# A change to a kernel

A Trainium2 kernel in Tile for eight cores. Each change is traced through the code before it is run; then its result is given, and at the end why.

## The inputs

From the reference program:

~~~python
kernel_name = 'mk_flamingo_gated_d1_seqx_r8_f01f62'
~~~

The reference program's inputs, by name, type and shape, before any split over the cores:

~~~text
x: bfloat16 [4, 256, 256]
fside_BxS2xS2_0: bfloat16 [4, 256, 256]
ctx_1024: bfloat16 [4, 256, 128]
g_xattn: bfloat16 [1]
g_ffn: bfloat16 [1]
L0_ffn_expert_wealth: bfloat16 [8]
L0_ffn_conf_W: bfloat16 [8, 256]
L0_ffn_conf_b: bfloat16 [8]
L0_ffn_base_gate: bfloat16 [256, 896]
L0_ffn_base_up: bfloat16 [256, 896]
L0_ffn_base_down: bfloat16 [896, 256]
L0_ffn_gate_A: bfloat16 [8, 256, 64]
L0_ffn_gate_B: bfloat16 [8, 64, 896]
L0_ffn_up_A: bfloat16 [8, 256, 64]
L0_ffn_up_B: bfloat16 [8, 64, 896]
L0_ffn_down_A: bfloat16 [8, 896, 64]
L0_ffn_down_B: bfloat16 [8, 64, 256]
~~~

## The kernel

This version passes the check below.

~~~python
import concourse.bass as bass
import concourse.tile as tile
from concourse import dve_ops, mybir
F32 = mybir.dt.float32
BF16 = mybir.dt.bfloat16
U32 = mybir.dt.uint32
ALU = mybir.AluOpType
ACTF = mybir.ActivationFunctionType
AX = mybir.AxisListType
EPS = 1e-6
LN_EPS = 1e-5
QMAX = 127.0
MAGIC = 12582912.0
SCALING = 0.25
NG = 4
GROUP = [list(range(8))]
def input_shard_spec():
    pair = ("core_a", "core_b")
    return {
        "x": (pair, None, None),
        "fside_BxS2xS2_0": (pair, None, None),
        "ctx_1024": (pair, None, None),
    }
def kernel(tc, ins, outs):
    nc = tc.nc
    with tc.tile_pool(name="sb", bufs=1) as sb, tc.tile_pool(
        name="ps", bufs=1, space=bass.MemoryType.PSUM
    ) as ps:
        every = sb.tile([128, 8, 256], BF16, name="every")
        mine = sb.tile([128, 256], BF16, name="mine")
        idf = sb.tile([128, 128], F32, name="idf")
        nc.gpsimd.memset(idf[:], 1.0)
        nc.gpsimd.affine_select(idf[:], idf[:], [[1, 128]], ALU.is_equal, 0.0, base=0, channel_multiplier=-1)
        with tc.collective(replica_groups=GROUP, shared_outs=[every[:]], sems=1) as cc:
            with tc.manual_schedule():
                body(tc, nc, ins, sb, ps, idf, mine)
            (recv,) = cc.sems
            inc = cc.remote_dma_broadcast_einops(every[:], mine[:], remote_sem=recv, repeat="R p f -> S p R f")
            cc.wait_inc(recv, inc, acquire=[every[:]])
        nc.sync.dma_start(out=outs[0][:].rearrange("b (h p) d -> p (b h) d", p=128), in_=every[:])
def body(tc, nc, ins, sb, ps, idf, mine):
    V, S, G, T, D = nc.vector, nc.scalar, nc.gpsimd, nc.tensor, nc.sync
    x = ins["x"][0]
    n = [0]
    def t(shape, dt=F32, name=None):
        n[0] += 1
        nm = name or f"t{n[0]}"
        return sb.tile(shape, dt, name=nm, tag=nm)
    nb = [0]
    def bank(shape, dt=F32, tag=None):
        n[0] += 1
        nb[0] += 1
        tag = tag or "b"
        return ps.tile(shape, dt, name=f"p{n[0]}", tag=tag, bufs=NG if tag == "g" else 8 - NG)
    xt = t([128, 2, 256], BF16, "xt")
    D.dma_start(out=xt[:], in_=x.rearrange("(j p) d -> p j d", p=128))
    wt = t([128, 2, 256], BF16, "wt")
    S.dma_start(out=wt[:], in_=ins["fside_BxS2xS2_0"][0].rearrange("(j p) d -> p j d", p=128))
    dwt = t([128, 2, 128], BF16, "dwt")
    S.dma_start(out=dwt[:], in_=ins["ctx_1024"][0].rearrange("(j p) d -> p j d", p=128))
    S.preload_act_table(ACTF.Silu)
    def load(name, shape, src):
        o = t(shape, BF16, name)
        D.dma_start(out=o[:], in_=src)
        return o
    cw = load("cw", [8, 256], ins["L0_ffn_conf_W"][:, :])
    gg = t([128, 2], BF16, "gg")
    D.dma_start(out=gg[:, 0:1], in_=ins["g_xattn"][:].partition_broadcast(128))
    D.dma_start(out=gg[:, 1:2], in_=ins["g_ffn"][:].partition_broadcast(128))
    bg = load("bg", [128, 2, 896], ins["L0_ffn_base_gate"][:].rearrange("(p k) i -> p k i", k=2))
    cb = load("cb", [128, 8], ins["L0_ffn_conf_b"][:].partition_broadcast(128))
    wea = load("wea", [128, 8], ins["L0_ffn_expert_wealth"][:].partition_broadcast(128))
    ga = t([128, 2, 8, 64], BF16, "ga")
    ua = t([128, 2, 8, 64], BF16, "ua")
    for o, nm in ((ga, "L0_ffn_gate_A"), (ua, "L0_ffn_up_A")):
        for k in range(2):
            D.dma_start(out=o[:, k], in_=ins[nm][:].rearrange("e (p k) r -> k p e r", k=2)[k])
    half = D.partition_id() % 2
    xo = load("xo", [128, 256], x[bass.ds(half * 128, 128), :])
    bu = load("bu", [128, 2, 896], ins["L0_ffn_base_up"][:].rearrange("(p k) i -> p k i", k=2))
    gb = load("gb", [128, 4, 896], ins["L0_ffn_gate_B"][:].flatten().rearrange("(j p i) -> p j i", p=128, i=896))
    ub = load("ub", [128, 4, 896], ins["L0_ffn_up_B"][:].flatten().rearrange("(j p i) -> p j i", p=128, i=896))
    da = t([128, 7, 8, 64], BF16, "da")
    for c in range(7):
        D.dma_start(out=da[:, c], in_=ins["L0_ffn_down_A"][:].rearrange("e (p c) r -> c p e r", c=7)[c])
    bd = load("bd", [128, 7, 256], ins["L0_ffn_base_down"][:].rearrange("(p c) h -> p c h", c=7))
    db = load("db", [128, 4, 256], ins["L0_ffn_down_B"][:].flatten().rearrange("(j p h) -> p j h", p=128, h=256))
    magic = t([128, 2], F32, "magic")
    V.memset(magic[:, 0:1], MAGIC)
    V.memset(magic[:, 1:2], -MAGIC)
    wu = t([128, 512], BF16, "wu")
    V.memset(wu[:], 1.0)
    nhalf = t([128, 1], F32, "nhalf")
    V.memset(nhalf[:], -0.5)
    vhalf = V.partition_id() % 2
    ones = t([128, 128], F32, "ones")
    V.memset(ones[:], 1.0)
    ecol = t([128, 4], F32, "ecol")
    G.iota(ecol[0:64, :], [[2, 4]], base=0, channel_multiplier=0, allow_small_or_imprecise_dtypes=True)
    G.iota(ecol[64:128, :], [[2, 4]], base=1, channel_multiplier=0, allow_small_or_imprecise_dtypes=True)
    idb = t([128, 128], BF16, "idb")
    V.tensor_copy(idb[:], idf[:])
    primed = []
    def prime():
        g = bank([128, 2, 2, 128], tag="g")
        primed.append(g)
        T.matmul(g[:].rearrange("p c s k -> p (c s k)"), lhsT=wu[:, 0:128], rhs=wu[:], start=True, stop=True)
    def warm(k):
        for _ in range(k):
            T.matmul(primed[-1][:, 0, 0], lhsT=wu[:, 0:128], rhs=wu[:, 0:128], start=False, stop=True, skip_group_check=True)
    def tr(o, i):
        T.transpose(o, i, (idf if i.dtype == F32 else idb)[: i.shape[0], : i.shape[0]])
    def row(o, col):
        T.transpose(o, col.broadcast_to([128, 128]), idf[:])
    def pow_nhalf(o, i):
        G.tensor_tensor(o, i, nhalf[:], ALU.pow)
    def absmax(o, i):
        V.tensor_reduce(o, i, AX.X, ALU.max, apply_absolute_value=True)
    def ln_stats(src, nt):
        st, mv, ve, rstd = t([128, nt, 6]), t([128, nt, 2]), t([128, nt]), t([128, nt])
        for j in range(nt):
            V.bn_stats(st[:, j, :], src[:, j, :])
        for j in range(nt):
            V.bn_aggr(mv[:, j, :], st[:, j, :])
        for j in range(nt):
            V.tensor_scalar(ve[:, j : j + 1], mv[:, j, 1:2], LN_EPS, None, ALU.add)
            pow_nhalf(rstd[:, j : j + 1], ve[:, j : j + 1])
        return mv, rstd
    prime()
    mv1, rstd1 = ln_stats(xt, 2)
    wTp = bank([128, 2, 256], BF16, tag="g")
    warm(15)
    for c in range(2):
        for j in range(2):
            tr(wTp[:, c, j * 128 : (j + 1) * 128], wt[:, j, c * 128 : (c + 1) * 128])
    dTp = bank([128, 256], BF16, tag="g")
    warm(3)
    for j in range(2):
        tr(dTp[:, j * 128 : (j + 1) * 128], dwt[:, j, :])
    cwp = bank([128, 2, 8], BF16, tag="g")
    for k in range(2):
        T.transpose(cwp[:, k, :], cw[:, k::2], idb[:8, :8])
    wa = t([128, 2, 256], BF16)
    S.activation(wa[:], wt[:], ACTF.Abs)
    da_ = t([128, 2, 128], BF16)
    S.activation(da_[:], dwt[:], ACTF.Abs)
    wT2 = t([128, 256], BF16)
    S.activation(wT2[:], dTp[:], ACTF.Copy)
    aw1, aw2 = t([128, 2]), t([128, 1])
    xn, xna = t([128, 2, 256]), t([128, 2, 256])
    xTp = [bank([128, 256]) for _ in range(2)]
    warm(8)
    for j in range(2):
        absmax(aw1[:, j : j + 1], wTp[:, j, :])
        V.tensor_scalar(xn[:, j, :], xt[:, j, :], mv1[:, j, 0:1], rstd1[:, j : j + 1], ALU.subtract, ALU.mult)
        for c in range(2):
            tr(xTp[c][:, j * 128 : (j + 1) * 128], xn[:, j, c * 128 : (c + 1) * 128])
    S.activation(xna[:, 0, :], xn[:, 0, :], ACTF.Abs)
    wT1 = t([128, 2, 256], BF16)
    S.activation(wT1[:], wTp[:], ACTF.Copy)
    S.activation(xna[:, 1, :], xn[:, 1, :], ACTF.Abs)
    def recip_floor(aw, kc):
        raw, L = t([128, kc]), t([128, kc])
        V.tensor_scalar(raw[:], aw[:], EPS, None, ALU.max)
        V.reciprocal(raw[:], raw[:])
        V.tensor_scalar(L[:], raw[:], EPS, 1e-12, ALU.mult, ALU.max)
        return raw, L
    def ratio(o, ax, raw, L):
        V.scalar_tensor_tensor(o, ax, raw, L, ALU.mult, ALU.max)
    raw1, L1 = recip_floor(aw1, 2)
    ax1, r1, inv1, s1 = t([128, 2]), t([128, 2]), t([128, 2]), t([128, 2])
    for c in range(2):
        cs = slice(c, c + 1)
        absmax(ax1[:, cs], xTp[c][:])
        ratio(r1[:, cs], ax1[:, cs], raw1[:, cs], L1[:, cs])
        pow_nhalf(inv1[:, cs], r1[:, cs])
    tg = t([128, 2])
    S.activation(tg[:], gg[:], ACTF.Tanh)
    xsT, wsT = t([128, 2, 256]), t([128, 2, 256])
    invb, sbk = bank([128, 256]), bank([128, 256])
    warm(20)
    for c in range(2):
        cs = slice(c, c + 1)
        row(invb[:, c * 128 : (c + 1) * 128], inv1[:, cs])
        V.tensor_tensor(s1[:, cs], r1[:, cs], inv1[:, cs], ALU.mult)
        S.activation(xsT[:, c, :], xTp[c][:], ACTF.Copy, scale=inv1[:, cs])
        row(sbk[:, c * 128 : (c + 1) * 128], s1[:, cs])
        S.activation(wsT[:, c, :], wT1[:, c, :], ACTF.Copy, scale=s1[:, cs])
        if c == 0:
            absmax(aw2[:], wT2[:])
    def row_scale(o, mag, rows):
        V.tensor_tensor_reduce(t([128, mag.shape[-1]])[:], mag, rows, 1.0 / QMAX, EPS / QMAX, ALU.mult, ALU.max, o)
    def quant(o, v, rows):
        V.custom_op(dve_ops.TENSOR_MUL_SAT, out=o, in0=v, in1=rows, s0=QMAX, s1=-QMAX)
    def rnd(o, v, eng=V):
        eng.tensor_scalar(o, v, MAGIC, MAGIC, ALU.add, ALU.subtract)
    xsc, rx1, wsc, rw1 = t([128, 2]), t([128, 2]), t([128, 2]), t([128, 2])
    for j in range(2):
        row_scale(xsc[:, j : j + 1], xna[:, j, :], invb[:])
    row_scale(wsc[:, 0:1], wa[:, 0, :], sbk[:])
    V.reciprocal(rx1[:], xsc[:])
    row_scale(wsc[:, 1:2], wa[:, 1, :], sbk[:])
    V.reciprocal(rw1[:], wsc[:])
    rxb, rwb, xsp = bank([128, 256]), bank([128, 256]), bank([128, 256])
    warm(10)
    for b, col in ((rxb, rx1), (rwb, rw1), (xsp, xsc)):
        for j in range(2):
            row(b[:, j * 128 : (j + 1) * 128], col[:, j : j + 1])
    xsb = t([128, 256])
    S.activation(xsb[:], xsp[:], ACTF.Copy)
    qx, qw = t([128, 2, 256]), t([128, 2, 256])
    xq, wq = t([128, 2, 256], BF16), t([128, 2, 256], BF16)
    for c in range(2):
        quant(qx[:, c, :], xsT[:, c, :], rxb[:])
    rnd(xq[:, 0, :], qx[:, 0, :], G)
    S.activation(qx[:, 1, :], qx[:, 1, :], ACTF.Identity, bias=magic[:, 0:1])
    S.activation(xq[:, 1, :], qx[:, 1, :], ACTF.Identity, bias=magic[:, 1:2])
    for c in range(2):
        quant(qw[:, c, :], wsT[:, c, :], rwb[:])
    for c in range(2):
        rnd(wq[:, c, :], qw[:, c, :])
    raw2, L2 = recip_floor(aw2, 1)
    cwT = t([128, 2, 8], F32, "cwT")
    V.tensor_copy(cwT[:], cwp[:])
    hwea = t([128, 8])
    V.tensor_scalar(hwea[:], wea[:], 0.5, None, ALU.mult)
    htg = t([128, 1])
    V.tensor_scalar(htg[:], tg[:, 1:2], 0.5, None, ALU.mult)
    hp = [bank([128, 256]) for _ in range(2)]
    warm(12)
    for m in range(2):
        for c in range(2):
            T.matmul(hp[m][:], lhsT=wq[:, c, m * 128 : (m + 1) * 128], rhs=xq[:, c, :], start=(c == 0), stop=(c == 1))
    csp = bank([128, 8])
    for k in range(2):
        T.matmul(csp[:], lhsT=ones[:], rhs=cwT[:, k, :], start=(k == 0), stop=(k == 1))
    csum = t([128, 8])
    S.activation(csum[:], csp[:], ACTF.Copy)
    gs, us, sg, a = t([128, 256]), t([128, 256]), t([128, 256]), t([128, 256])
    V.scalar_tensor_tensor(gs[:], hp[0][:], wsc[:, 0:1], xsb[:], ALU.mult, ALU.mult)
    S.activation(sg[:], gs[:], ACTF.Silu)
    V.scalar_tensor_tensor(us[:], hp[1][:], wsc[:, 1:2], xsb[:], ALU.mult, ALU.mult)
    for k, off in ((0, vhalf * 128), (1, 128 - vhalf * 128)):
        V.tensor_tensor(a[:, k * 128 : (k + 1) * 128], sg[:, bass.ds(off, 128)], us[:, bass.ds(off, 128)], ALU.mult)
    ax2, r2, inv2, s2 = t([128, 1]), t([128, 1]), t([128, 1]), t([128, 1])
    absmax(ax2[:], a[:])
    ratio(r2[:], ax2[:], raw2[:], L2[:])
    pow_nhalf(inv2[:], r2[:])
    aTp = bank([128, 128])
    warm(18)
    tr(aTp[:], a[:, 0:128])
    warm(14)
    aTa = t([128, 128])
    S.activation(aTa[:], aTp[:], ACTF.Abs)
    asT, dsT = t([128, 128]), t([128, 256])
    V.tensor_tensor(s2[:], r2[:], inv2[:], ALU.mult)
    inv2b, s2b = bank([128, 128]), bank([128, 128])
    row(inv2b[:], inv2[:])
    warm(1)
    row(s2b[:], s2[:])
    S.activation(asT[:], a[:, 0:128], ACTF.Copy, scale=inv2[:])
    S.activation(dsT[:], wT2[:], ACTF.Copy, scale=s2[:])
    asc, ra, dsc, rd = t([128, 1]), t([128, 1]), t([128, 2]), t([128, 2])
    row_scale(asc[:], aTa[:], inv2b[:])
    row_scale(dsc[:, 0:1], da_[:, 0, :], s2b[:])
    V.reciprocal(ra[:], asc[:])
    row_scale(dsc[:, 1:2], da_[:, 1, :], s2b[:])
    V.reciprocal(rd[:], dsc[:])
    cs2 = t([128, 1])
    V.tensor_tensor(cs2[:], asc[:], tg[:, 0:1], ALU.mult)
    rab, rdb, dsp = bank([128, 128]), bank([128, 256]), bank([128, 256])
    warm(8)
    row(rab[:], ra[:])
    warm(4)
    for b, col in ((rdb, rd), (dsp, dsc)):
        for j in range(2):
            row(b[:, j * 128 : (j + 1) * 128], col[:, j : j + 1])
    dsb = t([128, 256])
    S.activation(dsb[:], dsp[:], ACTF.Copy, scale=cs2[:])
    aqf, dqf = t([128, 128]), t([128, 256])
    aq, dq = t([128, 128], BF16), t([128, 256], BF16)
    quant(aqf[:], asT[:], rab[:])
    rnd(aq[:], aqf[:])
    for j in range(2):
        quant(dqf[:, j * 128 : (j + 1) * 128], dsT[:, j * 128 : (j + 1) * 128], rdb[:, j * 128 : (j + 1) * 128])
    rnd(dq[:], dqf[:])
    op = bank([128, 256])
    warm(6)
    T.matmul(op[:], lhsT=aq[:], rhs=dq[:], start=True, stop=True)
    x1 = t([128, 1, 256])
    V.tensor_tensor(x1[:, 0, :], op[:], dsb[:], ALU.mult)
    V.tensor_tensor(x1[:, 0, :], x1[:, 0, :], xo[:], ALU.add)
    for _ in range(NG):
        prime()
    banks = primed[-NG:]
    mv2, rstd2 = ln_stats(x1, 1)
    x1p = bank([128, 2, 128], tag="b")
    for k in range(2):
        tr(x1p[:, k, :], x1[:, 0, k::2])
    warm(8)
    x1T = t([128, 2, 128])
    S.activation(x1T[:], x1p[:], ACTF.Copy)
    cp = bank([128, 8], tag="b")
    for k in range(2):
        T.matmul(cp[:], lhsT=x1T[:, k, :], rhs=cwT[:, k, :], start=(k == 0), stop=(k == 1))
    zb = t([128, 8])
    xn2 = t([128, 256], BF16)
    V.tensor_scalar(xn2[:], x1[:, 0, :], mv2[:, 0, 0:1], rstd2[:], ALU.subtract, ALU.mult)
    V.scalar_tensor_tensor(zb[:], csum[:], mv2[:, 0, 0:1], cp[:], ALU.mult, ALU.subtract, reverse1=True)
    V.scalar_tensor_tensor(zb[:], zb[:], rstd2[:], cb[:], ALU.mult, ALU.add)
    x2p = bank([128, 2, 128], BF16, tag="b")
    warm(2)
    for k in range(2):
        tr(x2p[:, k, :], xn2[:, k::2])
    x2T = t([128, 2, 128], BF16)
    S.activation(x2T[:], x2p[:], ACTF.Copy)
    th = t([128, 8])
    S.activation(th[:], zb[:], ACTF.Tanh, scale=0.5)
    bids = t([128, 8])
    V.scalar_tensor_tensor(bids[:], th[:], 1.0, hwea[:], ALU.add, ALU.mult)
    m8, i8, idx = t([128, 8]), t([128, 8], U32), t([128, 2])
    V.max(m8[:], bids[:])
    V.max_index(i8[:], m8[:], bids[:])
    df, rw = t([128, 2]), t([128, 2])
    V.tensor_tensor(df[:, 0:1], m8[:, 0:1], m8[:, 1:2], ALU.subtract)
    V.tensor_tensor(df[:, 1:2], m8[:, 1:2], m8[:, 0:1], ALU.subtract)
    V.tensor_copy(idx[:], i8[:, 0:2])
    S.activation(rw[:], df[:], ACTF.Tanh, scale=0.5)
    V.tensor_scalar(rw[:], rw[:], 1.0, htg[:], ALU.add, ALU.mult)
    zT = []
    def zproj(A):
        zp = bank([128, 4, 128], tag="b")
        for j in range(4):
            for k in range(2):
                T.matmul(zp[:, j, :], lhsT=A[:, k, 2 * j : 2 * j + 2, :].rearrange("p e r -> p (e r)"), rhs=x2T[:, k, :], start=(j == 0 and k == 0), stop=(j == 3 and k == 1), skip_group_check=True)
        z = t([128, 4, 128], BF16)
        S.activation(z[:], zp[:], ACTF.Copy, scale=SCALING)
        zT.append(z)
    warm(4)
    zproj(ga)
    zproj(ua)
    ixp = bank([128, 256], tag="b")
    for s in range(2):
        row(ixp[:, s * 128 : (s + 1) * 128], idx[:, s : s + 1])
    ixr = t([128, 256], BF16)
    V.tensor_copy(ixr[:], ixp[:])
    mb = t([128, 4, 2, 128], BF16)
    for j in range(4):
        V.tensor_scalar(mb[:, j].rearrange("p s k -> p (s k)"), ixr[:], ecol[:, j : j + 1], None, ALU.is_equal)
    G.tensor_scalar(db[:], db[:], SCALING, None, ALU.mult)
    zm = [t([128, 4, 2, 128], BF16) for _ in range(2)]
    for m in range(2):
        V.tensor_tensor(zm[m][:], mb[:], zT[m][:].unsqueeze(2).broadcast_to([128, 4, 2, 128]), ALU.mult)
    wp = bank([128, 256], tag="b")
    for s in range(2):
        row(wp[:, s * 128 : (s + 1) * 128], rw[:, s : s + 1])
    wB = t([128, 2, 128], BF16)
    S.activation(wB[:], wp[:].rearrange("p (s k) -> p s k", s=2), ACTF.Copy)
    st = []
    for c in range(7):
        if c % 2 == 0:
            st.append(bank([128, 2, 2, 128], tag="b"))
        for m, B in enumerate((bg, bu)):
            for k in range(2):
                T.matmul(st[-1][:, c % 2, m], lhsT=B[:, k, c::7], rhs=x2T[:, k, :], start=(c % 2 == 0 and m == 0 and k == 0), stop=((c % 2 == 1 or c == 6) and m == 1 and k == 1), skip_group_check=True)
    pairs = [(0, 1), (2, 3), (4, 5), (6,)]
    gu, hw, hsum = [], {}, {}
    def seed(p):
        two = []
        for m in range(2):
            b = banks[2 * p + m] if 2 * p + m < NG else bank([128, 2, 2, 128], tag="g")
            k = len(pairs[p])
            S.activation(b[:, 0:k], st[p][:, 0:k, m].unsqueeze(2).broadcast_to([128, k, 2, 128]), ACTF.Copy)
            two.append(b)
        gu.append(two)
    def lora(p):
        k = len(pairs[p])
        for m, B in enumerate((gb, ub)):
            for i, c in enumerate(pairs[p]):
                for j in range(4):
                    T.matmul(gu[p][m][:, i], lhsT=B[:, j, c::7], rhs=zm[m][:, j], start=False, stop=(i == k - 1 and j == 3), skip_group_check=True)
        sl, uw, h = (t([128, k, 2, 128], BF16) for _ in range(3))
        hs = t([128, k, 128], BF16)
        S.activation(sl[:], gu[p][0][:, 0:k], ACTF.Silu)
        V.tensor_tensor(uw[:], gu[p][1][:, 0:k], wB[:].unsqueeze(1).broadcast_to([128, k, 2, 128]), ALU.mult)
        V.tensor_tensor(h[:], uw[:], sl[:], ALU.mult)
        V.tensor_tensor(hs[:], h[:, :, 0, :], h[:, :, 1, :], ALU.add)
        for i, c in enumerate(pairs[p]):
            hw[c] = h[:, i]
            hsum[c] = hs[:, i]
    def down(c, q):
        for j in (2 * q, 2 * q + 1):
            T.matmul(tp[q][:, j % 2, :], lhsT=da[:, c, 2 * j : 2 * j + 2, :].rearrange("p e r -> p (e r)"), rhs=hw[c], start=(c == 0 and j % 2 == 0), stop=(c == 6 and j % 2 == 1), skip_group_check=True)
    def base(c):
        T.matmul(yp[:], lhsT=hsum[c], rhs=bd[:, c, :], start=(c == 0), stop=False, skip_group_check=True)
    tm = t([128, 4, 256], BF16)
    def tmask(j):
        V.tensor_tensor(tm[:, j, :], tp[j // 2][:, j % 2, :], mb[:, j].rearrange("p s k -> p (s k)"), ALU.mult)
    seed(0)
    seed(1)
    lora(0)
    seed(2)
    lora(1)
    seed(3)
    lora(2)
    yp = bank([128, 256], tag="b")
    tp = [bank([128, 2, 256], tag="b") for _ in range(2)]
    for c in range(2):
        down(c, 0)
        down(c, 1)
    lora(3)
    for c in range(2, 4):
        down(c, 0)
        down(c, 1)
    for c in (4, 5, 6):
        down(c, 0)
    tmask(0)
    tmask(1)
    for c in (4, 5, 6):
        down(c, 1)
    tmask(2)
    tmask(3)
    for c in range(7):
        base(c)
    for j in range(4):
        for s in range(2):
            T.matmul(yp[:], lhsT=tm[:, j, s * 128 : (s + 1) * 128], rhs=db[:, j, :], start=False, stop=(j == 3 and s == 1), skip_group_check=True)
    V.tensor_tensor(mine[:], yp[:], x1[:, 0, :], ALU.add)
~~~

## The check

Each version is built for the chip and then run in the instruction-level simulator with its race detector on. The run must end, and the outputs must be finite and agree with the reference within bounds. A version can fail by a data race, a semaphore race, a deadlock, NaN or inf, wrong values, a read of memory that it has not written, or a refusal by the build. The simulator fills memory that was never written with NaN and refuses most reads of bytes that still belong to an earlier tile. Tile gives a tile its slot at its first write; tiles of one tag take their slots in the order in which the code first writes them, while other ready work may be reordered; a deadlock over slots is found when the kernel is built. The race detector takes semaphore waits and drains, with what follows from them, as order. Queue order serves between TensorE's matmuls and transposes, except in the row-tile case below; on another engine it does not order a compute instruction's write after an earlier compute instruction's read, whatever the distance. It also counts as data races, when nothing orders them, two engines on one PSUM bank and 32-partition quadrant, reads included; two matmuls from different row tiles of one tiling mode into one bank and quadrant; and two Pool instructions in which different Q7 cores both read or both write the same 16 partitions, the cores being counted from each operand's start partition. A wait on an engine's compute instruction covers its earlier compute instructions. Most reads of SBUF or PSUM bytes last written under another tensor's name are refused, padding included.

## Change 1, to the kernel above

~~~diff
--- before.py
+++ after.py
@@ -1,6 +1,7 @@
 import concourse.bass as bass
 import concourse.tile as tile
 from concourse import dve_ops, mybir
+from concourse.replica_groups import CoreAddress, get_dma_mask_from_physical, logical_to_physical_core_id
 F32 = mybir.dt.float32
 BF16 = mybir.dt.bfloat16
 U32 = mybir.dt.uint32
@@ -35,9 +36,22 @@
             with tc.manual_schedule():
                 body(tc, nc, ins, sb, ps, idf, mine)
             (recv,) = cc.sems
-            inc = cc.remote_dma_broadcast_einops(every[:], mine[:], remote_sem=recv, repeat="R p f -> S p R f")
-            cc.wait_inc(recv, inc, acquire=[every[:]])
-        nc.sync.dma_start(out=outs[0][:].rearrange("b (h p) d -> p (b h) d", p=128), in_=every[:])
+            to_rank0(tc, cc, recv, every, mine)
+        rows = outs[0][:].rearrange("b (h p) d -> p (b h) d", p=128)
+        nc.scalar.dma_start(out=rows[:, 0], in_=mine[:])
+        nc.sync.dma_start(out=rows[:, 1:8], in_=every[:, 1:8])
+def to_rank0(tc, cc, recv, every, mine):
+    for arm in tc.SwitchCoreId([mybir.EngineType.Pool]):
+        chip = arm.logical - arm.logical % 8
+        phys = [logical_to_physical_core_id(chip + k, arm.node_id_4) for k in range(8)]
+        masks = [get_dma_mask_from_physical(p, phys[0]) for p in phys]
+        rank = arm.logical % 8
+        if rank == 0:
+            cc.wait_entry_barrier(synchronizes=[every[:]])
+            cc.wait_inc(recv, sum(m.bit_count() for m in masks[1:]), acquire=[every[:]])
+        else:
+            to = CoreAddress.from_physical(phys[0])
+            cc.remote_dma(every[:, rank], mine[:], remote_sem=recv, pid=to.pnc, routing_id=to.rid, dma_engine_mask=masks[rank])
 def body(tc, nc, ins, sb, ps, idf, mine):
     V, S, G, T, D = nc.vector, nc.scalar, nc.gpsimd, nc.tensor, nc.sync
     x = ins["x"][0]
~~~

### Trace

1. The diff in order.
 - Import hunk: adds `CoreAddress`, `get_dma_mask_from_physical`, `logical_to_physical_core_id`. No memory is touched.
 - Collective hunk: drops `remote_dma_broadcast_einops` and the wait that every core ran; calls `to_rank0`. Touches `recv`, `every` [128, 8, 256] BF16 and `mine` [128, 256] BF16.
 - Output hunk: one DMA of `every[:]` becomes two, `rows[:, 0]` from `mine[:]` on the ACT queue and `rows[:, 1:8]` from `every[:, 1:8]` on the SP queue.
 - New `to_rank0`: a switch over cores on Pool. Rank 0 waits on the entry barrier and on `recv`; ranks 1 to 7 each issue one `remote_dma` into `every[:, rank]`.

2. Shapes of the output DMAs. `rows` is `"b (h p) d -> p (b h) d"` with p=128, which the passing code pairs with `every[:]`, so its middle dim is 8. `rows[:, 0]` is [128, 256], as is `mine[:]`. `rows[:, 1:8]` is [128, 7, 256], as is `every[:, 1:8]`. The two DRAM ranges are disjoint, so the two queues do not overlap in their writes. All dtypes are those of the tiles the passing code moved, and plain DMAs from ACT and SP are legal. These shapes fit.

3. Rank arithmetic. `chip = arm.logical - arm.logical % 8`, so for logical ids 0 to 7 `chip` is 0 and `phys` has 8 entries. Rank 1 sends into slot `every[:, 1]`, rank 4 into `every[:, 4]`, rank 7 into `every[:, 7]`. Each slot is 256 BF16, 512 bytes per partition. The seven slots 1 to 7 are disjoint and slot 0 gets nothing. On rank 0 slot 0 is not read, since `rows[:, 0]` takes `mine`. Rank r's block going to slot r agrees with the order `"R p f -> S p R f"` of the old broadcast.

4. The count on `recv`. Could rank 0 pass early or never? It waits for `sum(m.bit_count() for m in masks[1:])`. Each sender uses `dma_engine_mask=masks[rank]`, and the term for that rank is the bit count of the same mask, computed from the same pair `p, phys[0]`. For example, if every mask had 8 bits the sum would be 56 and seven senders would give 56. This requires one increment per engine of the mask. The Trainium skill's DMA page says each participating engine posts a strongly ordered +1 after its own data, which is in keeping with that; the accounting of `remote_dma` itself is not printed. The total is awaited, not a partial value, so many senders sharing one semaphore is not an early pass here: no increment beyond that sum is due in this exchange. No mismatch can be shown.

5. The entry barrier. Could a sender write into rank 0 before it is ready? `cc.wait_entry_barrier(synchronizes=[every[:]])` stands in rank 0's arm only, and the other arm goes straight to `remote_dma`. Whether `remote_dma` waits for the barrier itself is not printed. On the local side nothing earlier reads or writes `every`: it is allocated first, in a pool with `bufs=1`, under its own name, and `body` is never given it. So no local access of rank 0 stands before the arriving bytes for them to collide with. The order remains partly on unseen lines, and no failure follows from the printed ones.

6. Readiness of `mine`. The last line of `body` writes it: `V.tensor_tensor(mine[:], yp[:], x1[:, 0, :], ALU.add)`. The senders name `mine[:]` as source in `remote_dma`, and `rows[:, 0]` names it too. Tile derives these two read-after-write edges from the named operands. Two reads of one tile by two DMAs need no order between themselves. On rank 0 `mine` is read only by the local output DMA. This access closes on the VectorE write.

7. Who writes `every[:, 1:8]` on each core before `nc.sync.dma_start(out=rows[:, 1:8], in_=every[:, 1:8])`? That line stands outside the switch, so all eight cores run it.
 - Rank 0: slots 1 to 7 come from the seven senders, and `acquire=[every[:]]` follows the wait. Written.
 - Rank 1: its arm has one line that names `every`, the `remote_dma`, whose destination address is `CoreAddress.from_physical(phys[0])`. The bytes land in rank 0's SBUF. No other rank addresses rank 1, as every `to` is `phys[0]`.
 - Rank 4 and rank 7: the same. Slot 4 and slot 7 of their own copies are not written either, since their data goes to rank 0.
 So on seven of eight cores the 7 × 256 × 2 = 3584 bytes per partition read by the SP DMA have no writer at all.

8. Does anything else fill them? The removed broadcast did: its repeat pattern gave every core all eight blocks, and the removed `wait_inc` acquired them on every core. No `memset` of `every` exists. `shared_outs=[every[:]]` declares the tile to the collective, which can satisfy the builder's bookkeeping, but it moves no data. As the first tile of its pool, `every` holds no earlier tile's bytes, so the content is the simulator's fill for memory never written, NaN.

9. Consequence on those cores. The SP DMA reads unwritten SBUF and stores it into seven of the eight row blocks. Besides that, `rows[:, 0]` on rank 4 holds rank 4's block where the reference has rank 0's. Could this escape notice? Only if nothing inspects the DMA's source and the check looks at rank 0's output alone. The name `to_rank0` suggests such an intent, yet the printed code has no line that limits the output to one core, and `outs[0]` is written whole on each of them.

10. Weighing. Shapes, slot order and the semaphore sum hold, and the barrier rests on code not printed. The fault that the lines show on every schedule is the read of `every[:, 1:8]` on ranks 1 to 7, before which no core writes those bytes. It is met at the read, ahead of any comparison of values; if the read itself is let through, NaN in the output follows. The forecast is a read of unwritten memory, with the reservation that a check confined to rank 0 would see complete, correct data.

Verdict before the run: it reads memory that it has not written, or goes out of bounds (chance of passing: 36 in 100).

### Result

The version read memory that it had not written, or went out of bounds.

~~~text
concourse.bass_interp.WorkerFailure: Worker process crashed during simulation: 4 (exit code 1), 8 (exit code 1)
Worker 4 raised RuntimeError: Attempt to read data for sbuf tensor every_100 (id: 6) accessed memory that's uninitialized
(The other workers' errors are in this exception's `raised`, and on stderr.)
~~~

## Why change 1 failed

Another version passed the same check. Against the failing version:

~~~diff
--- before.py
+++ after.py
@@ -32,6 +32,7 @@
         idf = sb.tile([128, 128], F32, name="idf")
         nc.gpsimd.memset(idf[:], 1.0)
         nc.gpsimd.affine_select(idf[:], idf[:], [[1, 128]], ALU.is_equal, 0.0, base=0, channel_multiplier=-1)
+        nc.gpsimd.memset(every[:], 0.0)
         with tc.collective(replica_groups=GROUP, shared_outs=[every[:]], sems=1) as cc:
             with tc.manual_schedule():
                 body(tc, nc, ins, sb, ps, idf, mine)
~~~

The refused bytes are `every[:, 1:8]`, read by `nc.sync.dma_start(out=rows[:, 1:8], in_=every[:, 1:8])`; the message names the tensor and the workers 4 and 8, not the line, but no other printed line reads `every`. That line stands after the switch, so all eight cores run it.

Every sender addresses `CoreAddress.from_physical(phys[0])`. The seven blocks therefore land in rank 0's copy alone, and no line writes slots 1 to 7 on ranks 1 to 7. A declared count or `acquire=[every[:]]` orders reads but moves no bytes.

In the passing kernel the push `repeat="R p f -> S p R f"` filled all eight slots on every core, and `cc.wait_inc(recv, inc, acquire=[every[:]])` held the read until then. The change removed both.

The added `nc.gpsimd.memset(every[:], 0.0)` gives each core a local writer. On ranks 1 to 7 it supplies zeros, not the gathered blocks. It silences the refusal, and those cores still store their own `mine` followed by zeros. That the version passed indicates the check does not need the full result from them.

The deciding rule, no read of unwritten bytes, comes from the stated check and the message. No page shown describes such a refusal on the chip; there ranks 1 to 7 would store whatever their slots held, while rank 0's data is unaffected by this fault (not run).

The trace in hindsight. The forecast was right. Steps 7 and 8 decided it: no writer of slots 1 to 7 on seven cores, 7 × 256 × 2 = 3584 bytes per partition, and no fill once the broadcast is gone. Step 9 asked whether "nothing inspects the DMA's source"; the result settles that the read itself is refused.

False: step 1's "Rank 0 waits on the entry barrier and on `recv`", as far as it concerns `recv`, and step 4's "It waits for `sum(m.bit_count() for m in masks[1:])`": `wait_inc` by default executes nothing; later accesses of `every` wait for the declared count.

Step 5's barrier and step 4's per-engine accounting rested on unprinted lines. The passing version leaves both unchanged and passed, so neither failed there.

To carry over. When a broadcast to all cores becomes a send to one, check every read of the receive buffer that still runs on all cores: each core needs a writer of those bytes in its own memory.
